# A change to a kernel

A Trainium2 kernel in raw Bass. Each change is traced through the code before it is run; then its result is given, and at the end why.

## The inputs

From the reference program:

~~~python
kernel_name = 'mk_gnn_preln_d2_gnn_r8_ed3b66'
~~~

The reference program's inputs, by name, type and shape:

~~~text
x: float32 [12500, 128]
src: int32 [200000]
dst: int32 [200000]
edge_attr_3: float32 [200000, 3]
edge_attr_64: float32 [200000, 64]
edge_weight: float32 [200000]
L0_gnn_W1: float32 [320, 128]
L0_gnn_b1: float32 [128]
L0_gnn_ln_g: float32 [128]
L0_gnn_ln_b: float32 [128]
L0_gnn_W2: float32 [128, 128]
L0_gnn_b2: float32 [128]
L0_gnn_gate_w: float32 [64, 1]
L0_gnn_gate_b: float32 [1]
L0_gnn_W_ih: float32 [384, 128]
L0_gnn_b_ih: float32 [384]
L0_gnn_W_hh: float32 [384, 128]
L0_gnn_b_hh: float32 [384]
L1_gnn_W_up0: float32 [32, 32]
L1_gnn_W_up1: float32 [32, 32]
L1_gnn_mlp_w0: float32 [8, 64]
L1_gnn_mlp_b0: float32 [64]
L1_gnn_mlp_w1: float32 [64, 64]
L1_gnn_mlp_b1: float32 [64]
L1_gnn_mlp_w2: float32 [64, 128]
L1_gnn_mlp_b2: float32 [128]
L1_gnn_W_out0: float32 [64, 32]
L1_gnn_W_out1: float32 [64, 32]
~~~

## The kernel

This version passes the check below. Parts that the changes do not touch are left out, as marked.

~~~python
import concourse.bass as bass
from concourse import mybir
from contextlib import ExitStack
import math
F32 = mybir.dt.float32
BF16 = mybir.dt.bfloat16
I32 = mybir.dt.int32
ALU = mybir.AluOpType
ACT = mybir.ActivationFunctionType
AX = mybir.AxisListType
P = 128
D = 128
ED = 64
TILES = 4
GROUP = TILES * P
QUAD = 4 * P
# ... lines 17 to 20 left out
MUL = 32
NB = 8
HID = 64
# ... lines 24 to 31 left out
def layout(N, E):
    NP = -(-(N + 1 + P) // QUAD) * QUAD
    NG = -(-E // GROUP)
    NG = -(-NG // UNROLL) * UNROLL
    windows = N // P + 1
    J = -(-(NG * windows + UNROLL) // P)
    return NP, NG, J
def program(nc, io, N, E):
    NP, NG, J = layout(N, E)
# ... lines 41 to 57 left out
        def sb(name, shape, dt):
            return ctx.enter_context(nc.sbuf_tensor(name, shape, dt))
        keep = {
            "agg": sb("agg", [P, 2, NP], F32),
            "nodes": sb("nodes", [P, NP], F32),
# ... lines 63 to 77 left out
def node_tables(nc, io, dram, keep, NP, NG, J):
    agg, nodes, iota, ident, eps, ctl = (keep[k] for k in ("agg", "nodes", "iota", "ident", "eps", "ctl"))
    PG = NG // BATCH
    C = NG * GROUP // P
    NQ = NP // QUAD
    LAG, PEEL = 6, 12
    with ExitStack() as ctx:
        def sb(name, shape, dt):
            return ctx.enter_context(nc.sbuf_tensor("tables_" + name, shape, dt))
        def pb(name):
            return ctx.enter_context(nc.psum_tensor("tables_" + name, [P, 4, D], F32))
        def sem(name):
            return ctx.enter_context(nc.semaphore("tables_" + name))
# ... lines 91 to 125 left out
        vec = agg[:, 1, 0:3 * C].rearrange("p (c k) -> p c k", k=3)
# ... lines 127 to 133 left out
        w_in, centred, chain, zeroed = sem("w_in"), sem("centred"), sem("chain"), sem("zeroed")
        x_in = [sem(f"x_in{s}") for s in range(SLOTS)]
        stored = [sem(f"stored{s}") for s in range(SLOTS)]
        joining = sem("joining")
        measured, moments, scaled, normed_s, turned, hT_ready = (sem(n) for n in (
            "measured", "moments", "scaled", "normed", "turned", "hT_ready"))
        kept, multiplied, a_ready = sem("kept"), sem("multiplied"), sem("a_ready")
        part0, rest0, part1, part2 = (sem(n) for n in ("part0", "rest0", "part1", "part2"))
        dst_in, edges_in = sem("dst_in"), sem("edges_in")
        spans_out, spans_in, steps_out, steps_in = (sem(n) for n in ("spans_out", "spans_in", "steps_out", "steps_in"))
        spans, listing, listed, items, iotas = (sem(n) for n in ("spans", "listing", "listed", "items", "iotas"))
        numbered = sem("numbered")
        squared, summed, rooted, inverted, unit = (sem(n) for n in ("squared", "summed", "rooted", "inverted", "unit"))
        clipped, shifted, bell = sem("clipped"), sem("shifted"), sem("bell")
        items_out, y_out = sem("items_out"), sem("y_out")
        emb_out = [sem("emb_out0"), sem("emb_out1")]
        block = ctx.enter_context(nc.Block())
        def after(q, n):
            return isinstance(q, int) and q == n
        @block.sync
        def _(sp):
            sp.dma_start(dst_rows, io["dst_flat"].rearrange("a (p q e) -> (a p) q e", p=PG, q=BATCH)).then_inc(dst_in, 16)
            sp.dma_start(wab[:], io["w1_nodes"]).then_inc(w_in, 16)
            sp.dma_start(b1[:, 0, :], io["b1"].broadcast_to([P, D])).then_inc(w_in, 16)
            sp.dma_start(gate_b[:], io["gate_b"].broadcast_to([P, 1])).then_inc(w_in, 16)
            sp.dma_start(ident[:], io["ident"]).then_inc(w_in, 16)
            def step(q, s):
                if has_quad(q, NQ):
                    if reached(q, SLOTS):
                        sp.wait_ge(normed_s, q - SLOTS + 1)
                    sp.dma_start(x[:, s], quad_rows(io["x"], q)).then_inc(x_in[s], 16)
# ... lines 165 to 170 left out
                if after(q, 3):
# ... lines 172 to 177 left out
                    sp.dma_start(lo0[:], dram["group_lo"][:, 0:1].broadcast_to([P, 1])).then_inc(spans_in, 16)
# ... lines 179 to 194 left out
            with sp.If(several == 1):
                sp.dma_start(end_all, dram["group_end"].broadcast_to([P, NG])).then_inc(steps_in, 16)
                sp.dma_start(step_all, dram["group_step"].broadcast_to([P, NG])).then_inc(steps_in, 16)
# ... lines 198 to 211 left out
        def _(dve):
# ... lines 213 to 226 left out
            dve.wait_ge(w_in, 64)
            nc.vector.tensor_reduce(means[:, 0:2], wab[:], AX.X, ALU.add)
            nc.vector.tensor_reduce(means[:, 2:3], b1[:], AX.X, ALU.add).then_inc(chain, 1)
            dve.wait_ge(chain, 1)
            nc.vector.tensor_scalar(means[:], means[:], 1.0 / D, None, ALU.mult).then_inc(chain, 1)
# ... lines 232 to 240 left out
            def step(q, s):
# ... lines 242 to 247 left out
                if has_quad(q - 3, NQ):
# ... lines 249 to 252 left out
                    nc.vector.tensor_tensor(a_out[:, z, :, 0:D], a_ps[v][:], b1[:].broadcast_to([P, 4, D]),
                                            ALU.add).then_inc(a_ready, 1)
# ... lines 255 to 269 left out
                if has_quad(q - 1, NQ):
                    r, z, v = q - 1, (s - 1) % SLOTS, (s - 1) % 2
                    dve.wait_ge(scaled, 2 * r + 2)
                    if reached(r, 2):
                        dve.wait_ge(turned, r - 1)
                    for t in range(4):
# ... lines 276 to 282 stand in the diff
                    nc.vector.tensor_scalar(dist, dist, 0.0, 1.0, ALU.max, ALU.min).then_inc(clipped, 1)
                    dve.wait_ge(clipped, 2)
                    nc.vector.tensor_tensor(dist, dist, far, ALU.add).then_inc(clipped, 1)
                if after(q, 2):
                    dve.wait_ge(spans_in, 48)
                    then(nc.vector.tensor_scalar(work_row[:], extra_row[:], 1.0, None, ALU.add))
                    then(nc.vector.tensor_tensor_scan(end_row[:], one[:].broadcast_to([1, NG]), work_row[:], 0.0, ALU.mult, ALU.add))
                    then(nc.vector.tensor_tensor(work_row[:], end_row[:], work_row[:], ALU.subtract))
                    then(nc.vector.scalar_tensor_tensor(out=work_row[:], in0=work_row[:], scalar=-float(P), in1=lo_row[:],
                                                        op0=ALU.mult, op1=ALU.add))
                    nc.vector.memset(step_row[0:1, NG - 1:NG], 0.0)
                    nc.vector.tensor_tensor(step_row[0:1, 0:NG - 1], work_row[0:1, 1:NG], work_row[0:1, 0:NG - 1], ALU.subtract)
                    then(nc.vector.tensor_scalar(total[0:1, 0:1], end_row[0:1, NG - 1:NG], -1.0, None, ALU.add))
# ... lines 296 to 299 left out
                if after(q, 6):
                    dve.wait_ge(rooted, 1)
                    nc.vector.tensor_scalar(norm, norm, 1e-12, 1.0 / SQ3, ALU.add, ALU.mult).then_inc(inverted, 1)
                    dve.wait_ge(inverted, 1)
                    nc.vector.reciprocal(norm, norm).then_inc(inverted, 1)
            over_quads(dve, step, NQ, LAG, PEEL)
            several = dve.value_load(ctl[0:1, 1:2], min_val=0, max_val=1)
            with dve.If(several == 1):
# ... lines 308 to 310 left out
                nc.vector.tensor_scalar(base_of, slot, float(P), lo0[:, 0:1], ALU.mult, ALU.add).then_inc(listing, 1)
                dve.wait_ge(listing, done[0] + 1)
                with dve.Fori(0, NG) as g:
                    nc.vector.tensor_scalar(passed, slot, end_all[:, bass.ds(g, 1)], step_all[:, bass.ds(g, 1)],
                                            ALU.is_ge, ALU.mult)
                    nc.vector.scalar_tensor_tensor(out=group_of, in0=slot, scalar=end_all[:, bass.ds(g, 1)],
                                                   in1=group_of, op0=ALU.is_ge, op1=ALU.add).then_inc(listing, 1)
                    dve.wait_ge(listing, 2 * g + done[0] + 2)
                    nc.vector.tensor_tensor(base_of, base_of, passed, ALU.add).then_inc(listing, 1)
# ... lines 320 to 322 left out
                nc.vector.tensor_scalar(base_of, base_of, -float(NP - P), None, ALU.add).then_inc(listing, 1)
                dve.wait_ge(listing, summed_all + 1)
                nc.vector.tensor_tensor(group_int, group_of, live, ALU.mult)
                nc.vector.tensor_tensor(base_of, base_of, live, ALU.mult).then_inc(listing, 1)
                dve.wait_ge(listing, summed_all + 2)
                nc.vector.tensor_scalar(base_int, base_of, float(NP - P), None, ALU.add)
                nc.vector.tensor_scalar(base_f, base_of, float(NP - P), None, ALU.add).then_inc(listing, 1)
# ... lines 330 to 332 left out
        def _(act):
            nc.scalar.preload_act_table_set("natural_log_exp_and_others")
            act.wait_ge(spans, 1)
            def step(q, s):
# ... lines 337 to 346 left out
                if has_quad(q, NQ):
                    v = s % 2
                    act.wait_ge(moments, q + 1)
                    nc.scalar.activation(rstd[:, v], mv[:, v, :, 1], ACT.Ln, bias=keep["eps"][:]).then_inc(scaled, 1)
                    act.wait_ge(scaled, 2 * q + 1)
                    nc.scalar.activation(rstd[:, v], rstd[:, v], ACT.Exp, scale=-0.5).then_inc(scaled, 1)
                if has_quad(q - 1, NQ):
# ... lines 354 to 359 left out
                    nc.scalar.copy(nodes[:, bass.ds(r * QUAD, QUAD)], hT[:, v]).then_inc(kept, 1)
                if after(q, 0):
                    act.dma_start(dist, io["edge_dist"]).then_inc(edges_in, 16)
                    act.dma_start(vec, io["edge_vec"]).then_inc(edges_in, 16)
                if after(q, 2):
                    act.wait_ge(edges_in, 32)
                    for k, square in enumerate((emb[:, 0, :], emb[:, 1, :], norm)):
                        last = nc.scalar.activation(square, vec[:, :, k], ACT.Square)
                    last.then_inc(squared, 1)
                if after(q, 4):
# ... lines 370 to 379 stand in the diff
                                             scale=float(NB - 1)).then_inc(shifted, 1)
                        act.wait_ge(shifted, b + 1)
                        nc.scalar.activation(emb[:, b % 2, :], emb[:, b % 2, :], ACT.Exp, bias=log_height[:], scale=-0.5).then_inc(bell, 1)
                        act.wait_ge(bell, b + 1)
                        act.dma_start(dram["emb_edges"][b:b + 1, :].rearrange("a (p c) -> (a p) c", p=P),
                                      emb[:, b % 2, :]).then_inc(emb_out[b % 2], 16)
            over_quads(act, step, NQ, LAG, PEEL)
        @block.gpsimd
        def _(pool):
# ... lines 389 to 392 left out
            nc.gpsimd.memset(agg[:, 0, :], 0.0).then_inc(zeroed, 1)
            def step(q, s):
# ... lines 395 to 398 left out
                if after(q, 2):
                    pool.wait_ge(squared, 1)
                    nc.gpsimd.tensor_tensor(norm, norm, emb[:, 0, :], ALU.add).then_inc(summed, 1)
                    pool.wait_ge(summed, 1)
                    nc.gpsimd.tensor_tensor(norm, norm, emb[:, 1, :], ALU.add).then_inc(summed, 1)
                if after(q, 7):
                    pool.wait_ge(inverted, 2)
                    nc.gpsimd.tensor_tensor(vec, vec, norm.unsqueeze(2).broadcast_to([P, C, 3]), ALU.mult).then_inc(unit, 1)
                    pool.wait_ge(unit, 1)
# ... lines 408 to 423 stand in the diff
                if has_quad(q - 2, NQ):
                    r, v = q - 2, s % 2
                    pe.wait_ge(hT_ready, r + 1)
                    if reached(r, 2):
# ... lines 428 to 442 left out
            over_quads(pe, step, NQ, LAG, PEEL)
# ... lines 444 to 451 left out
def load_pass(nc, engine, table, item, count, highest):
    return nc.values_load_multi_w_load_instructions(
        table[0:1, bass.ds(item, count)], engines=(engine,), min_val=0, max_val=highest,
# ... lines 455 to 465 left out
def quad_use(q, s):
    return q // SLOTS + 1 if isinstance(q, int) else (q - s) // SLOTS + 1
def has_quad(q, NQ):
    return not isinstance(q, int) or 0 <= q < NQ
def quad_rows(table, q):
    return table[bass.ds(q * QUAD, QUAD), :].rearrange("(t p) d -> p t d", p=P)
def stage(item, drained, lag):
    return drained < lag and reached(item, lag)
def gated_edges(nc, io, dram, keep, NP, NG, J):
    agg, iota, ident, ctl = keep["agg"], keep["iota"], keep["ident"], keep["ctl"]
    PRE = D + 1
    MIN_PASSES, MAX_PASSES = NG // UNROLL, P * J // UNROLL
    with ExitStack() as ctx:
        def sb(name, shape, dt):
            return ctx.enter_context(nc.sbuf_tensor("gated_" + name, shape, dt))
        def pb(name, shape):
            return ctx.enter_context(nc.psum_tensor("gated_" + name, shape, F32))
        def sem(name):
            return ctx.enter_context(nc.semaphore("gated_" + name))
        w_edge = sb("w_edge", [P, 2, PRE], F32)
        w_mean = sb("w_mean", [P, 2], F32)
        ln_g = sb("ln_g", [P, D], F32)
        ln_b = sb("ln_b", [P, 1, D], F32)
# ... lines 489 to 505 left out
        w_in, centred, chain = sem("w_in"), sem("centred"), sem("chain")
        meta_in, edge_in, gathered, base_in, started = (keep[k] for k in ("meta_in", "edge_in", "gathered", "base_in", "started"))
        by_edge_built, turned, by_node_built = sem("by_edge_built"), sem("turned"), sem("by_node_built")
        pre_mm, pre_summed, squares, logs, measured = (sem(n) for n in ("pre_mm", "pre_summed", "squares", "logs", "measured"))
        scaled, normed_s, gated, msg_ready, agg_mm, acc_done = (sem(n) for n in ("scaled", "normed", "gated", "msg_ready", "agg_mm", "acc_done"))
        block = ctx.enter_context(nc.Block())
        def use(item, u):
# ... lines 513 to 521 stand in the diff
                if u == 0:
                    loaded["group"] = load_pass(nc, mybir.EngineType.SP, dram["item_group"], w, UNROLL, NG - 1)
                    loaded["base"] = load_pass(nc, mybir.EngineType.SP, dram["item_base"], w, UNROLL, NP - P)
                g, first = loaded["group"][u], loaded["base"][u]
                if u % BATCH == 0:
                    if reached(w, UNROLL):
                        sp.wait_ge(by_edge_built, w - UNROLL + BATCH)
                    sp.dma_start(base[:, u:u + BATCH],
                                 dram["item_base_f"][0:1, bass.ds(w, BATCH)].broadcast_to([P, BATCH])).then_inc(base_in[u // BATCH], 16)
                if reached(w, UNROLL):
                    sp.wait_ge(pre_summed, w - UNROLL + 1)
                sp.dma_start(meta[:, u], io["meta"][bass.ds(g, 1)].rearrange("a p k -> (a p) k")).then_inc(meta_in[u], 16)
                sp.dma_start(feat[:, u], io["edge_feat"][bass.ds(g, 1)].rearrange("a p k -> (a p) k")).then_inc(edge_in[u], 16)
                if reached(w, BATCH):
                    sp.wait_ge(pre_mm, w - BATCH + 1)
                sp.dma_start(b_win[:, u % BATCH], dram["b_table"][bass.ds(first, P), :]).then_inc(edge_in[u], 16)
            over_items(sp, step, passes, 0)
        @block.gpsimd
        def _(pool):
            passes = pool.value_load(ctl[0:1, 0:1], min_val=MIN_PASSES - 1, max_val=MAX_PASSES - 1) + 1
            def step(w, u, drained):
# ... lines 543 to 546 left out
                for i in range(TILES):
                    nc.gpsimd.indirect_dma_start(
                        gath[:, u, i, :], None, dram["a_table"],
                        bass.IndirectOffsetOnAxis(ap=meta[:, u, i:i + 1], axis=0)).then_inc(gathered[u], 16)
            over_items(pool, step, passes, 0)
        @block.tensor
        def _(pe):
            passes = pe.value_load(ctl[0:1, 0:1], min_val=MIN_PASSES - 1, max_val=MAX_PASSES - 1) + 1
            pe.wait_ge(centred, 1)
            def step(w, u, drained):
# ... lines 557 to 564 left out
                if stage(w, drained, 5):
# ... lines 566 to 572 left out
                    for i in range(TILES):
                        last = nc.tensor.matmul(agg_ps[v][:, P:2 * P], gate[:, v, i:i + 1].broadcast_to([P, P]), by_edge[:, z, i, :],
# ... lines 575 to 595 left out
        def _(dve):
            passes = dve.value_load(ctl[0:1, 0:1], min_val=MIN_PASSES - 1, max_val=MAX_PASSES - 1) + 1
            dve.wait_ge(w_in, 48)
            nc.vector.tensor_reduce(w_mean[:], w_edge[:, :, 0:D], AX.X, ALU.add).then_inc(chain, 1)
            dve.wait_ge(chain, 1)
            nc.vector.tensor_scalar(w_mean[:], w_mean[:], 1.0 / D, None, ALU.mult).then_inc(chain, 1)
            dve.wait_ge(chain, 2)
            for half in range(2):
                last = nc.vector.tensor_scalar(w_edge[:, half, 0:D], w_edge[:, half, 0:D], w_mean[:, half:half + 1],
# ... lines 605 to 607 left out
            def step(w, u, drained):
                if u == 0:
                    loaded["first"] = load_pass(nc, mybir.EngineType.DVE, dram["sum_base"], w,
                                                UNROLL if drained < 0 else SUM_LAG, NP - P)
                if stage(w, drained, 3):
# ... lines 613 to 617 left out
                    nc.vector.tensor_tensor(
                        pre[:, v].rearrange("p (t h) d -> p t h d", h=2),
                        pre_ps[v][:, :, 0:2 * PRE].rearrange("p t (h d) -> p t h d", h=2),
                        gath[:, z].rearrange("p (t h) d -> p t h d", h=2), ALU.add).then_inc(pre_summed, 1)
                if stage(w, drained, 4):
# ... lines 623 to 626 left out
                    nc.vector.tensor_scalar(gate[:, v], gexp[:, v], 1.0, None, ALU.add).then_inc(gated, 1)
                    for i in range(TILES):
                        last = nc.vector.scalar_tensor_tensor(out=msg[:, v, i, :], in0=pre[:, v, i, 0:D],
                                                              scalar=rstd[:, v, i:i + 1], in1=ln_g[:],
                                                              op0=ALU.mult, op1=ALU.mult)
                    last.then_inc(scaled, 1)
                    dve.wait_ge(gated, 2 * r + 1)
                    nc.vector.reciprocal(gate[:, v], gate[:, v]).then_inc(gated, 1)
                    dve.wait_ge(scaled, r + 1)
                    nc.vector.tensor_tensor(msg[:, v], msg[:, v], ln_b[:].broadcast_to([P, TILES, D]),
                                            ALU.add).then_inc(normed_s, 1)
                if stage(w, drained, 0):
# ... lines 639 to 642 left out
                    nc.vector.scalar_tensor_tensor(
                        out=by_edge[:, u], in0=iota[:].unsqueeze(1).broadcast_to([P, TILES, P]), scalar=base[:, u:u + 1],
                        in1=meta[:, u, TILES:2 * TILES].unsqueeze(2).broadcast_to([P, TILES, P]),
                        op0=ALU.add, op1=ALU.is_equal).then_inc(by_edge_built, 1)
                if stage(w, drained, SUM_LAG):
                    r, v, first = w - SUM_LAG, u % 2, loaded["first"][u]
                    dve.wait_ge(agg_mm, r + 1)
                    if reached(r, 1):
                        dve.wait_ge(acc_done, r)
                    nc.vector.tensor_tensor(agg[:, :, bass.ds(first, P)], agg[:, :, bass.ds(first, P)],
                                            agg_ps[v][:, 0:2 * P].rearrange("p (c n) -> p c n", c=2), ALU.add).then_inc(acc_done, 1)
# ... lines 654 to 659 stand in the diff
                if stage(w, drained, 1):
                    r, v = w - 1, (u - 1) % 2
                    act.wait_ge(turned, r + 1)
                    if reached(r, 2):
                        act.wait_ge(pre_mm, r - 1)
# ... lines 665 to 692 left out
def gru_nodes(nc, io, dram, keep, NP):
    agg, ident, nodes = keep["agg"], keep["ident"], keep["nodes"]
    NQ = NP // QUAD
    UP = 1.0 / float(MUL) ** 0.5
    GRU_LAG, GRU_PEEL, UP_LAG, UP_PEEL = 4, 8, 2, 4
    with ExitStack() as ctx:
        def sb(name, shape, dt):
            return ctx.enter_context(nc.sbuf_tensor("gru_" + name, shape, dt))
        def pb(name):
            return ctx.enter_context(nc.psum_tensor("gru_" + name, [P, QUAD], F32))
        def sem(name):
            return ctx.enter_context(nc.semaphore("gru_" + name))
        w2 = sb("w2", [P, D], F32)
        b2 = sb("b2", [P, 1], F32)
        w_ih = sb("w_ih", [P, 3 * D], F32)
        w_hh = sb("w_hh", [P, 3 * D], F32)
        b_ih = sb("b_ih", [P, 3], F32)
        b_hh = sb("b_hh", [P, 3], F32)
        b_sum = sb("b_sum", [P, 3], F32)
        w_up = sb("w_up", [P, D], F32)
        x = sb("x", [P, SLOTS, 4, D], F32)
        mT = sb("mT", [P, 2, QUAD], F32)
        rT = sb("rT", [P, QUAD], F32)
        zT = sb("zT", [P, 2, QUAD], F32)
        nT = sb("nT", [P, 2, QUAD], F32)
        oT = sb("oT", [P, 2, QUAD], F32)
# ... lines 719 to 724 left out
        h2T = sb("h2T", [P, 2, QUAD], F32)
# ... lines 726 to 729 left out
        w_in, biases = sem("w_in"), sem("biases")
        x_in = [sem(f"x_in{s}") for s in range(SLOTS)]
        m_mm, m_copied, rz_mm, in_mm, rz_ready = (sem(n) for n in ("m_mm", "m_copied", "rz_mm", "in_mm", "rz_ready"))
        n_in, n_ready, diff, mixed, o_turned = (sem(n) for n in ("n_in", "n_ready", "diff", "mixed", "o_turned"))
        joining = sem("joining")
        x1_ready, measured, moments, noted, kept, rooted, inverted = (sem(n) for n in (
            "x1_ready", "measured", "moments", "noted", "kept", "rooted", "inverted"))
        normed, h_turned, h2T_ready, u_mm, u_ready = (sem(n) for n in ("normed", "h_turned", "h2T_ready", "u_mm", "u_ready"))
        u_stored = [sem(f"u_stored{s}") for s in range(SLOTS)]
        cleared = sem("cleared")
        block = ctx.enter_context(nc.Block())
        def flat(t):
# ... lines 742 to 748 stand in the diff
                    if reached(q, SLOTS):
                        sp.wait_ge(x1_ready, q - SLOTS + 1)
                    sp.dma_start(x[:, s], quad_rows(io["x"], q)).then_inc(x_in[s], 16)
            def up_step(q, s):
                if has_quad(q - 2, NQ):
# ... lines 754 to 762 left out
        def _(pe):
            pe.wait_ge(w_in, 16 * 7)
            def gru_step(q, s):
                if has_quad(q, NQ):
                    cols = bass.ds(q * QUAD, QUAD)
                    if reached(q, 1):
                        pe.wait_ge(m_copied, q)
                    nc.tensor.matmul(m_ps[:], w2[:], agg[:, 0, cols], start=True, stop=True).then_inc(m_mm, 1)
                if has_quad(q - 1, NQ):
                    r, v = q - 1, (s - 1) % 2
                    cols = bass.ds(r * QUAD, QUAD)
# ... lines 774 to 776 left out
                    for k, out in enumerate((r_ps, z_ps)):
                        nc.tensor.matmul(out[:], w_hh[:, k * D:(k + 1) * D], nodes[:, cols], start=True, stop=False)
                        nc.tensor.matmul(out[:], w_ih[:, k * D:(k + 1) * D], mT[:, v], start=False, stop=True).then_inc(rz_mm, 1)
                    if reached(r, 1):
                        pe.wait_ge(n_in, 2 * r)
                    nc.tensor.matmul(n_ps[:], w_hh[:, 2 * D:3 * D], nodes[:, cols], start=True, stop=True)
                    nc.tensor.matmul(i_ps[:], w_ih[:, 2 * D:3 * D], mT[:, v], start=True, stop=True).then_inc(in_mm, 1)
# ... lines 784 to 791 left out
            def up_step(q, s):
# ... lines 793 to 800 left out
                if has_quad(q - 2, NQ):
# ... lines 802 to 804 left out
                        pe.wait_ge(u_ready, r - 1)
                    for t in range(4):
                        last = nc.tensor.matmul(u_pair[v][:, t * P:(t + 1) * P], h2T[:, v, t * P:(t + 1) * P], w_up[:], start=True, stop=True)
                    last.then_inc(u_mm, 1)
            over_quads(pe, gru_step, NQ, GRU_LAG, GRU_PEEL)
# ... lines 810 to 815 stand in the diff
                    r, v = q - 2, s % 2
                    act.wait_ge(n_in, 2 * r + 2)
                    nc.scalar.activation(nT[:, v], nT[:, v], ACT.Tanh, bias=b_ih[:, 2:3]).then_inc(n_ready, 1)
                if has_quad(q - 1, NQ):
                    r, v = q - 1, (s - 1) % 2
# ... lines 821 to 846 left out
        def _(pool):
            def gru_step(q, s):
                if has_quad(q - 2, NQ):
                    r, v = q - 2, s % 2
                    pool.wait_ge(diff, r + 1)
                    nc.gpsimd.tensor_tensor(oT[:, v], oT[:, v], zT[:, v], ALU.mult).then_inc(mixed, 1)
                    pool.wait_ge(mixed, 2 * r + 1)
                    nc.gpsimd.tensor_tensor(oT[:, v], oT[:, v], nT[:, v], ALU.add).then_inc(mixed, 1)
            over_quads(pool, gru_step, NQ, GRU_LAG, GRU_PEEL)
            pool.wait_ge(m_copied, NQ)
            nc.gpsimd.memset(agg[:], 0.0).then_inc(cleared, 1)
            pool.wait_ge(cleared, 1)
        @block.vector
        def _(dve):
            dve.wait_ge(w_in, 16 * 7)
            nc.vector.tensor_tensor(b_sum[:], b_ih[:], b_hh[:], ALU.add).then_inc(biases, 1)
            def gru_step(q, s):
                if has_quad(q - 4, NQ):
# ... lines 865 to 869 left out
                    nc.vector.tensor_tensor(flat(x1[:, v]), flat(x[:, z]), o_ps[:], ALU.add).then_inc(x1_ready, 1)
# ... lines 871 to 877 left out
                    nc.vector.tensor_copy(nodes[:, bass.ds(r * QUAD, QUAD)], flat(x1[:, v])).then_inc(kept, 1)
# ... lines 879 to 885 left out
                if has_quad(q, NQ):
# ... lines 887 to 890 left out
                    nc.vector.scalar_tensor_tensor(out=mT[:, v], in0=agg[:, 1, bass.ds(q * QUAD, QUAD)], scalar=b2[:, 0:1],
                                                   in1=m_ps[:], op0=ALU.mult, op1=ALU.add).then_inc(m_copied, 1)
                if has_quad(q - 2, NQ):
# ... lines 894 to 897 left out
                    nc.vector.tensor_tensor(oT[:, v], nodes[:, bass.ds(r * QUAD, QUAD)], nT[:, v], ALU.subtract).then_inc(diff, 1)
                if has_quad(q - 4, NQ):
                    r, v = q - 4, s % 2
                    dve.wait_ge(moments, r + 1)
                    nc.vector.tensor_copy(mv_all[:, bass.ds(4 * r, 4), :], mv[:, v]).then_inc(noted, 1)
                if has_quad(q - 1, NQ):
# ... lines 904 to 908 left out
                    nc.vector.scalar_tensor_tensor(out=nT[:, v], in0=n_ps[:], scalar=b_hh[:, 2:3], in1=rT[:],
                                                   op0=ALU.add, op1=ALU.mult).then_inc(n_in, 1)
                    dve.wait_ge(n_in, 2 * r + 1)
                    nc.vector.tensor_tensor(nT[:, v], nT[:, v], i_ps[:], ALU.add).then_inc(n_in, 1)
            def up_step(q, s):
                if has_quad(q, NQ):
# ... lines 915 to 917 left out
                    for t in range(4):
                        last = nc.vector.tensor_scalar(h2[:, v, t, :], nodes[:, bass.ds(q * QUAD + t * P, P)],
                                                       mv_all[:, bass.ds(4 * q + t, 1), 0], rstd[:, bass.ds(4 * q + t, 1)],
                                                       ALU.subtract, ALU.mult)
# ... lines 922 to 928 left out
def tensor_edges(nc, io, dram, keep, NP, NG, J):
    agg, iota, ctl = keep["agg"], keep["iota"], keep["ctl"]
# ... lines 931 to 933 left out
    VEC = slice(MUL, 4 * MUL)
    with ExitStack() as ctx:
        def sb(name, shape, dt):
            return ctx.enter_context(nc.sbuf_tensor("tensor_" + name, shape, dt))
        def pb(name, shape):
            return ctx.enter_context(nc.psum_tensor("tensor_" + name, shape, F32))
        def sem(name):
            return ctx.enter_context(nc.semaphore("tensor_" + name))
        mlp0 = sb("mlp0", [P, P], F32)
        mlp1 = sb("mlp1", [P, P], F32)
        mlp2 = sb("mlp2", [P, 2 * D], F32)
        bias0 = sb("bias0", [P, 1], F32)
        bias1 = sb("bias1", [P, 1], F32)
        bias2 = sb("bias2", [1, 2 * D], F32)
# ... lines 948 to 959 left out
        prod = sb("prod", [P, TILES, 3, MUL], F32)
        dot = sb("dot", [P, TILES, MUL], F32)
# ... lines 962 to 965 left out
        w_in, cleared, split, ready = sem("w_in"), sem("cleared"), sem("split"), sem("ready")
        meta_in, edge_in, gathered, base_in, started = (keep[k] for k in ("meta_in", "edge_in", "gathered", "base_in", "started"))
        h0_mm, h0_ready, h1_mm, h1_ready, w_mm = (sem(n) for n in ("h0_mm", "h0_ready", "h1_mm", "h1_ready", "w_mm"))
        built, scal, prods, dots, msg_ready, agg_mm, acc_done = (sem(n) for n in ("built", "scal", "prods", "dots", "msg_ready", "agg_mm", "acc_done"))
        block = ctx.enter_context(nc.Block())
        def use(item, u):
# ... lines 972 to 981 stand in the diff
                    loaded["group"] = load_pass(nc, mybir.EngineType.SP, dram["item_group"], w, UNROLL, NG - 1)
                g = loaded["group"][u]
                if u % BATCH == 0:
                    if reached(w, UNROLL):
                        sp.wait_ge(built, w - UNROLL + BATCH)
                    sp.dma_start(base[:, u:u + BATCH],
                                 dram["item_base_f"][0:1, bass.ds(w, BATCH)].broadcast_to([P, BATCH])).then_inc(base_in[u // BATCH], 16)
# ... lines 989 to 994 stand in the diff
                    sp.dma_start(emb[half * NB:(half + 1) * NB, u],
                                 dram["emb_edges"][:, bass.ds(g * GROUP + half * HALF, HALF)]).then_inc(edge_in[u], 16)
            over_items(sp, step, passes, 0)
        @block.gpsimd
        def _(pool):
            passes = pool.value_load(ctl[0:1, 0:1], min_val=MIN_PASSES - 1, max_val=MAX_PASSES - 1) + 1
            meta_before = pool.snap(16 * passes)
            def step(w, u, drained):
# ... lines 1003 to 1006 left out
                for i in range(TILES):
                    nc.gpsimd.indirect_dma_start(
                        gath[:, u, i, :], None, dram["u_table"],
                        bass.IndirectOffsetOnAxis(ap=meta[:, u, i:i + 1], axis=0)).then_inc(gathered[u], 16)
            over_items(pool, step, passes, 0)
        @block.tensor
        def _(pe):
# ... lines 1014 to 1016 left out
            pe.wait_ge(w_in, 16 * 6)
            def step(w, u, drained):
                if stage(w, drained, 2):
# ... lines 1020 to 1023 left out
                    for t in range(2):
# ... lines 1025 to 1027 left out
                        last = nc.tensor.matmul(out, h1[:, v, t * P:(t + 1) * P], mlp2[:], start=False, stop=True)
                    last.then_inc(w_mm, 1)
                if stage(w, drained, 0):
# ... lines 1031 to 1033 left out
                    nc.tensor.matmul(h0_ps[:, 0:HALF], mlp0[:], emb[:, u], start=True, stop=True).then_inc(h0_mm, 1)
                if stage(w, drained, 1):
# ... lines 1036 to 1039 left out
                    nc.tensor.matmul(h1_ps[:, 0:HALF], mlp1[:], h0[:, v], start=True, stop=True).then_inc(h1_mm, 1)
                if stage(w, drained, 4):
# ... lines 1042 to 1045 left out
                    for c in range(2):
                        for i in range(TILES):
                            last = nc.tensor.matmul(agg_ps[a][:, c * P:(c + 1) * P],
                                                    msg[:, v, i, MUL + c * P:MUL + (c + 1) * P], by_edge[:, v, i, :],
                                                    start=(i == 0), stop=(i == TILES - 1))
                    last.then_inc(agg_mm, 1)
# ... lines 1052 to 1057 stand in the diff
                if stage(w, drained, 0):
                    v = u % 2
                    act.wait_ge(h0_mm, w + 1)
                    if reached(w, 2):
                        act.wait_ge(h1_mm, w - 1)
                    nc.scalar.activation(h0[:, v], h0_ps[:, 0:HALF], ACT.Silu, bias=bias0[:]).then_inc(h0_ready, 1)
                if stage(w, drained, 1):
# ... lines 1065 to 1068 left out
                    nc.scalar.activation(h1[:, v], h1_ps[:, 0:HALF], ACT.Silu, bias=bias1[:]).then_inc(h1_ready, 1)
            over_items(act, step, passes, 1)
        @block.vector
        def _(dve):
# ... lines 1073 to 1076 left out
            nc.vector.memset(emb[:], 0.0).then_inc(cleared, 1)
            nc.vector.memset(ones[:], 1.0)
            dve.wait_ge(w_in, 16 * 6)
            nc.vector.tensor_copy(bias2_part[:, 0, :], bias2[:]).then_inc(split, 1)
            dve.wait_ge(split, 1)
            nc.vector.tensor_tensor(bias2_rest[:], bias2[:], bias2_part[:, 0, :], ALU.subtract).then_inc(split, 1)
# ... lines 1083 to 1089 left out
            def step(w, u, drained):
                if u == 0:
                    loaded["first"] = load_pass(nc, mybir.EngineType.DVE, dram["sum_base"], w,
                                                UNROLL if drained < 0 else SUM_LAG, NP - P)
                if stage(w, drained, SUM_LAG):
# ... lines 1095 to 1098 left out
                    nc.vector.tensor_tensor(agg[:, :, bass.ds(first, P)], agg[:, :, bass.ds(first, P)],
                                            agg_ps[a][:, 0:2 * P].rearrange("p (c n) -> p c n", c=2), ALU.add).then_inc(acc_done, 1)
                if stage(w, drained, 3):
# ... lines 1102 to 1106 left out
                    nc.vector.scalar_tensor_tensor(
                        out=by_edge[:, v], in0=iota[:].unsqueeze(1).broadcast_to([P, TILES, P]), scalar=base[:, z:z + 1],
                        in1=meta[:, z, TILES:2 * TILES].unsqueeze(2).broadcast_to([P, TILES, P]),
                        op0=ALU.add, op1=ALU.is_equal).then_inc(built, 1)
# ... lines 1111 to 1113 left out
                    vec = g[:, :, VEC].rearrange("p i (c k) -> p i c k", c=3)
                    if reached(r, 1):
                        dve.wait_ge(dots, r)
                    nc.vector.tensor_tensor(prod[:], vec, y[:, z].unsqueeze(3).broadcast_to([P, TILES, 3, MUL]),
                                            ALU.mult).then_inc(prods, 1)
                    dve.wait_ge(w_mm, r + 1)
                    nc.vector.tensor_tensor(m[:, :, 0:2 * MUL].rearrange("p i (j k) -> p i j k", j=2),
                                            wt[:, :, 0:2 * MUL].rearrange("p i (j k) -> p i j k", j=2),
                                            g[:, :, 0:MUL].unsqueeze(2).broadcast_to([P, TILES, 2, MUL]), ALU.mult).then_inc(scal, 1)
                    dve.wait_ge(prods, r + 1)
# ... lines 1124 to 1133 stand in the diff
                    nc.vector.scalar_tensor_tensor(out=m[:, :, 2 * MUL:3 * MUL], in0=dot[:], scalar=1.0 / SQ3,
                                                   in1=wt[:, :, 2 * MUL:3 * MUL], op0=ALU.mult, op1=ALU.mult).then_inc(msg_ready, 1)
            over_items(dve, step, passes, SUM_LAG)
def output_nodes(nc, io, dram, keep, NP):
    agg, nodes = keep["agg"], keep["nodes"]
    NQ = NP // QUAD
    LAG, PEEL = 3, 4
    SCALE = 1.0 / (float(2 * MUL) ** 0.5 * 16.0)
    with ExitStack() as ctx:
        def sb(name, shape, dt):
# ... lines 1144 to 1157 stand in the diff
            sp.dma_start(w_out[:], io["w_out"]).then_inc(w_in, 16)
            def step(q, s):
                if has_quad(q - 3, NQ):
                    r, z = q - 3, (s - 3) % SLOTS
                    sp.wait_ge(out_ready, r + 1)
                    sp.dma_start(quad_rows(io["out"], r), out[:, z].rearrange("p (t d) -> p t d", d=D)).then_inc(stored[z], 16)
            over_quads(sp, step, NQ, LAG, PEEL)
# ... lines 1165 to 1168 left out
        def _(act):
            def step(q, s):
                if has_quad(q, NQ):
                    if reached(q, SLOTS):
                        act.wait_ge(out_mm, q - SLOTS + 1)
                    nc.scalar.copy(sums[:, s, 0], agg[:, 0, bass.ds(q * QUAD, QUAD)]).then_inc(copied[0], 1)
# ... lines 1175 to 1181 stand in the diff
                    for c in range(2):
                        pe.wait_ge(copied[c], r + 1)
                    if reached(r, SLOTS):
# ... lines 1185 to 1196 stand in the diff
                        dve.wait_ge(out_mm, q - SLOTS + 1)
                    nc.vector.tensor_copy(sums[:, s, 1], agg[:, 1, bass.ds(q * QUAD, QUAD)]).then_inc(copied[1], 1)
                if has_quad(q - 2, NQ):
                    r, z = q - 2, (s - 2) % SLOTS
# ... lines 1201 to 1208 stand in the diff
    import concourse.bacc as bacc
    from concourse.bass_utils import run_bass_kernel_spmd
    a = {k: np.asarray(v) for k, v in inputs.items()}
    N, E = a["x"].shape[0], a["src"].shape[0]
    NP, NG, J = layout(N, E)
    EP = NG * GROUP
    def padded(rows, n, value=0):
        out = np.full((n,) + rows.shape[1:], value, rows.dtype)
        out[:rows.shape[0]] = rows
        return out
    def by_tile(edges):
        v = edges.reshape(NG, 2, 2, P, -1)
        return np.ascontiguousarray(v.transpose(0, 3, 2, 1, 4)).reshape(NG, P, TILES, -1)
    src, dst = padded(a["src"], EP), padded(a["dst"], EP, N)
    feat = padded(a["edge_attr_64"], EP).reshape(NG, 2, GROUP // 2, ED)
    vec = by_tile(padded(a["edge_attr_3"], EP))
    w1 = a["L0_gnn_W1"]
    f32 = np.float32
    w1_edges = np.zeros((2, ED, 2, D + 1), f32)
    mlp0, mlp1 = np.zeros((P, 2, HID), f32), np.zeros((2, HID, 2, HID), f32)
    mlp2 = np.zeros((2, HID, 2, D), f32)
    order = [1, 0, 3, 2]
    w3 = a["L1_gnn_mlp_w2"].reshape(HID, 4, MUL)[:, order].reshape(HID, D)
    b3 = a["L1_gnn_mlp_b2"].reshape(4, MUL)[order].reshape(D)
    for half in range(2):
        w1_edges[half, :, half, 0:D] = w1[2 * D:]
        w1_edges[half, :, half, D] = a["L0_gnn_gate_w"][:, 0]
        mlp0[half * NB:(half + 1) * NB, half] = a["L1_gnn_mlp_w0"]
        mlp1[half, :, half] = a["L1_gnn_mlp_w1"]
# ... lines 1238 to 1250 stand in the diff
        "dst_flat": dst.reshape(1, EP),
        "edge_feat": feat.transpose(0, 1, 3, 2).reshape(NG, P, GROUP // 2),
        "edge_vec": vec.transpose(1, 0, 2, 3).reshape(P, NG * TILES, 3),
        "edge_dist": padded(a["edge_weight"], EP).reshape(P, EP // P),
        "ident": np.eye(P, dtype=f32),
        "w1_nodes": w1[:2 * D].reshape(2, D, D).transpose(1, 0, 2),
        "b1": a["L0_gnn_b1"].reshape(1, D),
        "w1_edges": w1_edges.reshape(P, 2, D + 1),
        "gate_b": a["L0_gnn_gate_b"].reshape(1, 1),
        "ln_g": a["L0_gnn_ln_g"].reshape(1, D),
        "ln_b": a["L0_gnn_ln_b"].reshape(1, D),
        "w2": a["L0_gnn_W2"],
        "b2": a["L0_gnn_b2"].reshape(D, 1),
        "w_ih": a["L0_gnn_W_ih"].T,
        "w_hh": a["L0_gnn_W_hh"].T,
        "b_ih": a["L0_gnn_b_ih"].reshape(3, D).T,
        "b_hh": a["L0_gnn_b_hh"].reshape(3, D).T,
        "w_up": w_up.reshape(D, D),
        "mlp0": mlp0.reshape(P, P),
        "mlp1": mlp1.reshape(P, P),
        "mlp2": mlp2.reshape(P, 2 * D),
# ... lines 1272 to 1278 stand in the diff
    io = {k: nc.dram_tensor(f"in_{k}", v.shape, mybir.dt.from_np(v.dtype), kind="ExternalInput").ap() for k, v in arrays.items()}
    io["out"] = nc.dram_tensor("out_nodes", (NP, D), F32, kind="ExternalOutput").ap()
    program(nc, io, N, E)
    result = run_bass_kernel_spmd(nc, [{f"in_{k}": v for k, v in arrays.items()}], core_ids=[0])
    return result.results[0]["out_nodes"][:N]
~~~

## The check

Each version is built for the chip and then run in the instruction-level simulator with its race detector on. The run must end, and the outputs must be finite and agree with the reference within bounds. A version can fail by a data race, a semaphore race, a deadlock, NaN or inf, wrong values, a read of memory that it has not written, or a refusal by the build. The simulator fills memory that was never written with NaN and refuses most reads of bytes that still belong to an earlier tile.

## Change 1, to the kernel above

~~~diff
--- before.py
+++ after.py
@@ -276,7 +276,7 @@
                         last = nc.vector.tensor_scalar(normed[:, v, t, :], x[:, z, t, :], mv[:, v, t, 0:1], rstd[:, v, t:t + 1],
                                                        ALU.subtract, ALU.mult)
                     last.then_inc(normed_s, 1)
-                if after(q, 3):
+                if after(q, 1):
                     dve.wait_ge(edges_in, 32)
                     nc.vector.tensor_scalar(far, dist, 1.0, 4.0, ALU.is_gt, ALU.mult).then_inc(clipped, 1)
                     dve.wait_ge(clipped, 1)
@@ -370,10 +370,11 @@
                     act.wait_ge(summed, 2)
                     nc.scalar.activation(norm, norm, ACT.Sqrt).then_inc(rooted, 1)
                     nc.scalar.preload_act_table_set("natural_log_exp_and_others")
+                if after(q, 3):
                     act.wait_ge(clipped, 3)
                     act.wait_ge(iotas, 1)
                 for b in range(NB):
-                    if after(q, 4 + b):
+                    if after(q, 3 + b):
                         if b >= 2:
                             act.wait_ge(emb_out[b % 2], 16 * (b // 2))
                         nc.scalar.activation(emb[:, b % 2, :], dist, ACT.Square, bias=centers[:, b:b + 1],
@@ -408,16 +409,14 @@
                     pool.dma_start(dram["y_edges"], vec.rearrange("p c k -> p (c k)")).then_inc(y_out, 16)
                 if after(q, PEEL - 1):
                     pool.wait_ge(y_out, 16)
-                    nc.gpsimd.memset(agg[:, 1, 0:4 * C], 0.0).then_inc(zeroed, 1)
-                if after(q, max(NQ - 1, PEEL)):
                     for out in emb_out:
                         pool.wait_ge(out, 16 * NB // 2)
-                    nc.gpsimd.memset(agg[:, 1, 4 * C:NP], 0.0).then_inc(zeroed, 1)
+                    nc.gpsimd.memset(agg[:, 1, :], 0.0).then_inc(zeroed, 1)
             over_quads(pool, step, NQ, LAG, PEEL)
             pool.wait_ge(normed_s, NQ)
             nc.gpsimd.iota(slot, [[1, J]], base=0, channel_multiplier=J, allow_small_or_imprecise_dtypes=True).then_inc(numbered, 1)
             pool.wait_ge(numbered, 1)
-            pool.wait_ge(zeroed, 3)
+            pool.wait_ge(zeroed, 2)
         @block.tensor
         def _(pe):
             def step(q, s):
@@ -513,9 +512,6 @@
             return item // UNROLL + 1 if isinstance(item, int) else (item - u) // UNROLL + 1
         @block.sync
         def _(sp):
-            sp.dma_start(w_edge[:], io["w1_edges"]).then_inc(w_in, 16)
-            sp.dma_start(ln_g[:], io["ln_g"].broadcast_to([P, D])).then_inc(w_in, 16)
-            sp.dma_start(ln_b[:, 0, :], io["ln_b"].broadcast_to([P, D])).then_inc(w_in, 16)
             passes = sp.value_load(ctl[0:1, 0:1], min_val=MIN_PASSES - 1, max_val=MAX_PASSES - 1) + 1
             loaded = {}
             def step(w, u, drained):
@@ -654,6 +650,9 @@
             over_items(dve, step, passes, SUM_LAG)
         @block.scalar
         def _(act):
+            act.dma_start(w_edge[:], io["w1_edges"]).then_inc(w_in, 16)
+            act.dma_start(ln_g[:], io["ln_g"].broadcast_to([P, D])).then_inc(w_in, 16)
+            act.dma_start(ln_b[:, 0, :], io["ln_b"].broadcast_to([P, D])).then_inc(w_in, 16)
             nc.scalar.preload_act_table_set("natural_log_exp_and_others")
             passes = act.value_load(ctl[0:1, 0:1], min_val=MIN_PASSES - 1, max_val=MAX_PASSES - 1) + 1
             def step(w, u, drained):
@@ -742,7 +741,7 @@
             return t.rearrange("p t d -> p (t d)")
         @block.sync
         def _(sp):
-            for tile, name in ((w2, "w2"), (b2, "b2"), (w_ih, "w_ih"), (w_hh, "w_hh"), (b_ih, "b_ih"), (b_hh, "b_hh"), (w_up, "w_up")):
+            for tile, name in ((w2, "w2"), (b2, "b2"), (w_ih, "w_ih"), (w_hh, "w_hh")):
                 sp.dma_start(tile[:], io[name]).then_inc(w_in, 16)
             def gru_step(q, s):
                 if has_quad(q, NQ):
@@ -810,6 +809,8 @@
             over_quads(pe, up_step, NQ, UP_LAG, UP_PEEL)
         @block.scalar
         def _(act):
+            for tile, name in ((b_ih, "b_ih"), (b_hh, "b_hh"), (w_up, "w_up")):
+                act.dma_start(tile[:], io[name]).then_inc(w_in, 16)
             act.wait_ge(biases, 1)
             def gru_step(q, s):
                 if has_quad(q - 2, NQ):
@@ -972,10 +973,7 @@
             return item // UNROLL + 1 if isinstance(item, int) else (item - u) // UNROLL + 1
         @block.sync
         def _(sp):
-            for tile, name in ((mlp0, "mlp0"), (mlp1, "mlp1"), (mlp2, "mlp2"), (bias0, "mlp_b0"), (bias1, "mlp_b1"), (bias2, "mlp_b2")):
-                sp.dma_start(tile[:], io[name]).then_inc(w_in, 16)
             passes = sp.value_load(ctl[0:1, 0:1], min_val=MIN_PASSES - 1, max_val=MAX_PASSES - 1) + 1
-            sp.wait_ge(cleared, 1)
             loaded = {}
             def step(w, u, drained):
                 if u == 0:
@@ -989,6 +987,8 @@
                 if reached(w, UNROLL):
                     sp.wait_ge(msg_ready, w - UNROLL + 1)
                 sp.dma_start(meta[:, u], io["meta"][bass.ds(g, 1)].rearrange("a p k -> (a p) k")).then_inc(meta_in[u], 16)
+                if isinstance(w, int) and w == 0:
+                    sp.wait_ge(cleared, 1)
                 sp.dma_start(y[:, u].rearrange("p i k -> p (i k)"),
                              dram["y_edges"][:, bass.ds(g * (TILES * 3), TILES * 3)]).then_inc(edge_in[u], 16)
                 for half in range(2):
@@ -1052,6 +1052,8 @@
             over_items(pe, step, passes, SUM_LAG)
         @block.scalar
         def _(act):
+            for tile, name in ((mlp0, "mlp0"), (mlp1, "mlp1"), (mlp2, "mlp2"), (bias0, "mlp_b0"), (bias1, "mlp_b1"), (bias2, "mlp_b2")):
+                act.dma_start(tile[:], io[name]).then_inc(w_in, 16)
             passes = act.value_load(ctl[0:1, 0:1], min_val=MIN_PASSES - 1, max_val=MAX_PASSES - 1) + 1
             act.wait_ge(w_in, 16 * 6)
             def step(w, u, drained):
@@ -1124,10 +1126,11 @@
                     if reached(r, 1):
                         dve.wait_ge(msg_ready, r)
                     nc.vector.tensor_reduce(dot[:], prod[:].rearrange("p i c k -> p i k c"), AX.X, ALU.add).then_inc(dots, 1)
-                    nc.vector.tensor_tensor(m[:, :, 3 * MUL:6 * MUL].rearrange("p i (c k) -> p i c k", c=3), vec,
+                    by_component = m[:, :, 3 * MUL:9 * MUL].rearrange("p i (c j k) -> p i j c k", c=3, j=2)
+                    nc.vector.tensor_tensor(by_component[:, :, 0], vec,
                                             wt[:, :, 3 * MUL:4 * MUL].unsqueeze(2).broadcast_to([P, TILES, 3, MUL]), ALU.mult)
                     dve.wait_ge(scal, r + 1)
-                    nc.vector.tensor_tensor(m[:, :, 6 * MUL:9 * MUL].rearrange("p i (c k) -> p i c k", c=3),
+                    nc.vector.tensor_tensor(by_component[:, :, 1],
                                             m[:, :, 0:MUL].unsqueeze(2).broadcast_to([P, TILES, 3, MUL]),
                                             y[:, z].unsqueeze(3).broadcast_to([P, TILES, 3, MUL]), ALU.mult)
                     dve.wait_ge(dots, r + 1)
@@ -1144,14 +1147,14 @@
             return ctx.enter_context(nc.sbuf_tensor("final_" + name, shape, dt))
         def sem(name):
             return ctx.enter_context(nc.semaphore("final_" + name))
-        w_out = sb("w_out", [P, 2, D], F32)
+        w_out = sb("w_out", [P, 2, D // 2], F32)
         sums = sb("sums", [P, SLOTS, 2, QUAD], F32)
         out = sb("out", [P, SLOTS, QUAD], F32)
         out_ps = [ctx.enter_context(nc.psum_tensor(f"final_out_ps{i}", [P, QUAD], F32)) for i in range(SLOTS)]
         w_in = sem("w_in")
         stored = [sem(f"stored{s}") for s in range(SLOTS)]
         copied = [sem("copied0"), sem("copied1")]
-        out_mm, out_ready = sem("out_mm"), sem("out_ready")
+        scaled, out_mm, out_ready = sem("scaled"), sem("out_mm"), sem("out_ready")
         block = ctx.enter_context(nc.Block())
         @block.sync
         def _(sp):
@@ -1175,7 +1178,7 @@
             over_quads(act, step, NQ, LAG, PEEL)
         @block.tensor
         def _(pe):
-            pe.wait_ge(w_in, 16)
+            pe.wait_ge(scaled, 1)
             def step(q, s):
                 if has_quad(q - 1, NQ):
                     r, z = q - 1, (s - 1) % SLOTS
@@ -1185,12 +1188,14 @@
                         pe.wait_ge(out_ready, r - SLOTS + 1)
                     for t in range(4):
                         for c in range(2):
-                            last = nc.tensor.matmul(out_ps[z][:, t * P:(t + 1) * P], sums[:, z, c, t * P:(t + 1) * P], w_out[:, c, :],
-                                                    start=(c == 0), stop=(c == 1))
+                            last = nc.tensor.matmul(out_ps[z][:, t * P + c * D // 2:t * P + (c + 1) * D // 2],
+                                                    sums[:, z, c, t * P:(t + 1) * P], w_out[:, c, :], start=True, stop=True)
                     last.then_inc(out_mm, 1)
             over_quads(pe, step, NQ, LAG, PEEL)
         @block.vector
         def _(dve):
+            dve.wait_ge(w_in, 16)
+            nc.vector.tensor_scalar(w_out[:], w_out[:], SCALE, None, ALU.mult).then_inc(scaled, 1)
             def step(q, s):
                 if has_quad(q, NQ):
                     if reached(q, SLOTS):
@@ -1201,8 +1206,12 @@
                     dve.wait_ge(out_mm, r + 1)
                     if reached(r, SLOTS):
                         dve.wait_ge(stored[z], 16 * (quad_use(r, z) - 1))
-                    nc.vector.scalar_tensor_tensor(out=out[:, z], in0=out_ps[z][:], scalar=SCALE, in1=nodes[:, bass.ds(r * QUAD, QUAD)],
-                                                   op0=ALU.mult, op1=ALU.add).then_inc(out_ready, 1)
+                    new, sums_out = (y.rearrange("p (t d) -> p t d", t=4) for y in (out[:, z], out_ps[z][:]))
+                    old = nodes[:, bass.ds(r * QUAD, QUAD)].rearrange("p (t d) -> p t d", t=4)
+                    nc.vector.tensor_tensor(new[:, :, 0:MUL], sums_out[:, :, 0:MUL], old[:, :, 0:MUL], ALU.add)
+                    nc.vector.tensor_tensor(new[:, :, MUL:D].rearrange("p t (k c) -> p t c k", c=3),
+                                            sums_out[:, :, MUL:D].rearrange("p t (c k) -> p t c k", c=3),
+                                            old[:, :, MUL:D].rearrange("p t (k c) -> p t c k", c=3), ALU.add).then_inc(out_ready, 1)
             over_quads(dve, step, NQ, LAG, PEEL)
 def kernel(**inputs):
     import numpy as np
@@ -1238,13 +1247,14 @@
         mlp2[half, :, half] = w3
     w_up = np.zeros((D, 4, MUL), f32)
     w_up[0:MUL, 0] = a["L1_gnn_W_up0"]
-    w_out = np.zeros((8, MUL, D), f32)
-    w_out[0, :, 0:MUL] = a["L1_gnn_W_out0"][0:MUL]
-    w_out[1, :, 0:MUL] = a["L1_gnn_W_out0"][MUL:]
+    w_out = np.zeros((2, 2, 2, MUL, 2, MUL), f32)
+    w_out[0, 0, 0, :, 0] = a["L1_gnn_W_out0"][0:MUL]
+    w_out[0, 0, 1, :, 0] = a["L1_gnn_W_out0"][MUL:]
     for c in range(3):
         w_up[MUL + c::3, 1 + c] = a["L1_gnn_W_up1"]
-        w_out[2 + c, :, MUL + c::3] = a["L1_gnn_W_out1"][MUL:]
-        w_out[5 + c, :, MUL + c::3] = a["L1_gnn_W_out1"][0:MUL]
+        pair, half = divmod(1 + c, 2)
+        w_out[pair, half, 0, :, half] = a["L1_gnn_W_out1"][MUL:]
+        w_out[pair, half, 1, :, half] = a["L1_gnn_W_out1"][0:MUL]
     arrays = {
         "x": padded(a["x"], NP),
         "meta": np.concatenate([by_tile(src), by_tile(dst)], axis=2)[..., 0],
@@ -1272,7 +1282,7 @@
         "mlp_b0": np.concatenate([a["L1_gnn_mlp_b0"]] * 2).reshape(P, 1),
         "mlp_b1": np.concatenate([a["L1_gnn_mlp_b1"]] * 2).reshape(P, 1),
         "mlp_b2": np.concatenate([b3, b3]).reshape(1, 2 * D),
-        "w_out": w_out.reshape(2, P, D).transpose(1, 0, 2),
+        "w_out": w_out.reshape(2, P, D // 2).transpose(1, 0, 2),
     }
     arrays = {k: np.ascontiguousarray(v) for k, v in arrays.items()}
     nc = bacc.Bacc("TRN2", target_bir_lowering=False, num_devices=1)
~~~

### Trace

1. Hunks in order.
- H1: the DVE clip of `dist` (`far`, `clipped`, `edges_in`) moves from q=3 to q=1.
- H2: ACT's waits on `clipped`, `iotas` move to q=3; the `emb` bell loop runs at q=3+b, not 4+b (`emb`, `shifted`, `bell`, `emb_out`).
- H3: Pool's two memsets of `agg[:, 1]` merge into one at q=PEEL-1=11; `zeroed` ends at 2.
- H4/H5: `w_edge`, `ln_g`, `ln_b` loads move from SP to ACT (`w_in`).
- H6/H7: three GRU weight loads move to ACT.
- H8/H9/H10: six MLP loads move to ACT; `sp.wait_ge(cleared, 1)` moves into step w=0.
- H11: message columns 96..287 are interleaved as (c j k).
- H12 to H15: `w_out` becomes [P,2,64]; new semaphore `scaled`; eight single matmuls per `out_ps[z]`; two output adds.
- H16/H17: host layout of `w_out`.

2. H1. Can DVE at q=1 block for ever on `dve.wait_ge(edges_in, 32)`? ACT issues the `dist` and `vec` loads in `after(q, 0)`, behind `act.wait_ge(spans, 1)` and `act.wait_ge(moments, 1)` for quad 0. The normalising at DVE q=1 already waits on `scaled >= 2`, which ACT gives in the same step 0, just above those two DMAs. No printed wait lies between, so no cycle. `clipped` still counts 1, 2, 3.

3. H2, who uses `emb`. At q=2 ACT writes the squares: `for k, square in enumerate((emb[:, 0, :], emb[:, 1, :], norm))`, then `squared` becomes 1. Pool at q=2 reads both halves:
`nc.gpsimd.tensor_tensor(norm, norm, emb[:, 0, :], ALU.add).then_inc(summed, 1)`, then `pool.wait_ge(summed, 1)`, then the same with `emb[:, 1, :]`, giving `summed` = 2.
The bell loop reuses the halves: `nc.scalar.activation(emb[:, b % 2, :], dist, ACT.Square, ...)`.

4. Old order on ACT. At q=4, `act.wait_ge(summed, 2)` came first, then Sqrt, the `clipped`/`iotas` waits, and then b=0. So both Pool reads had completed before the first overwrite.

5. New order on ACT, by hand.
- q=3: quad work, `wait_ge(clipped, 3)`, `wait_ge(iotas, 1)`, b=0 writes `emb[:, 0, :]`; b<2, so no `emb_out` wait.
- q=4: `wait_ge(summed, 2)`, Sqrt, b=1 writes `emb[:, 1, :]`, which is ordered after Pool's read.
- q=5: b=2 waits `emb_out[0] >= 16`.
- q=8: b=5 waits `emb_out[1] >= 32`.
- q=10: b=7 waits `emb_out[1] >= 48`; both end at 64.
Does any wait ahead of b=0 follow Pool's read of `emb[:, 0, :]`?
- `clipped` = 3 comes from DVE at q=1 and depends only on `edges_in`.
- `iotas` is one count, for constants; its increment is in lines left out. Pool's printed q=2 adds increment only `summed`.
- `moments >= 4` comes from DVE on quad 3. The printed DVE lines wait on `scaled`, `turned`, `edges_in`, `spans_in`, and first on `rooted` at q=6; none names `summed`.
- The only printed waits on `summed` are Pool's own and ACT's at q=4.
Pool lines 395 to 398 and ACT lines 337 to 346 are left out. In Pool's step they stand above the q=2 block, so an increment there that follows the read comes from Pool's step 3 or later; the printed lines give no such chain.
The Trainium skill, "Trainium Architecture — The Big Picture", says the engines run in parallel and synchronise only through semaphores. Finding: ACT's write of `emb[:, 0, :]` at q=3 and Pool's read of it at q=2 have no ordering: write after read across engines.

6. H3. At q=11 Pool waits `y_out >= 16` and each `emb_out >= 16 * 8 // 2 = 64`. The last bell now issues at ACT q=10, which is the reason for the shift. ACT reaching q=10 needs Pool at most through earlier steps on the printed lines, so no cycle shows. Those waits follow the last reads of `vec`, `norm`, `dist` and `emb`; `far` is last read before `clipped` = 3, which ACT waited on. Increments of `zeroed`: line 393 and this memset, 2, matching `wait_ge(zeroed, 2)`. Which other scratch views lie in `agg[:, 1]` is left out.

7. H4 to H10. The moved loads have equal dtypes on both sides as before, and the Trainium skill, "DMA: Bandwidth & Descriptors", says ACT issues plain HWDGE copies like SP. Totals are unchanged: 3×16 = 48, (4+3)×16 = 112, 6×16 = 96, and the printed waits ask for the full totals, so mixed increments cannot meet them early. In the GRU, ACT issues its loads before `act.wait_ge(biases, 1)`; DVE gives `biases` after `w_in >= 112`. Acyclic.
`cleared` guards `memset(emb[:], 0.0)`. The new wait stands above the `emb` DMAs of w=0; `base` and `meta`, now ahead of it, are not cleared. It fires only for an integer w; `reached(w, UNROLL)` and `use` handle integer items, while `over_items` itself is left out.

8. H11 with H16. The matmuls read `msg` columns 32..159 (pair 0) and 160..287 (pair 1). Pair 0 rows: two scalar blocks, then c=0 j=0, c=0 j=1. Pair 1: c=1 j=0,1, then c=2 j=0,1. Host: `divmod(1,2)` = (0,1), `divmod(2,2)` = (1,0), `divmod(3,2)` = (1,1), rows (half, j, k). j=0 is the old `vec` term with `W_out1[MUL:]`, j=1 the `y` term with `W_out1[0:MUL]`, as in the old rows 2+c and 5+c. Size: 2·128·64, reshaped to (2, P, 64). The operands keep three free dims. Layout agrees.

9. H12 to H14. `c * D // 2` is 0 or 64; the outputs are columns t·128+0..63 and +64..127 of one 512-column bank. All have `start=True, stop=True`. The Trainium skill, "PSUM — Partial Sum Buffer", says a first matmul clears bits, not data, so packed non-accumulating outputs survive. PE waits `scaled >= 1`, incremented by the in-place scale, which waits `w_in >= 16`.

10. H15. PSUM columns per t: 0..31 scalar, then c=0, 1, 2 blocks, read as (c k); `new` and `old` are viewed (k c), the old `MUL + c::3` layout. Each add has one PSUM input, and the two write disjoint columns. `out_ready` rides on the second add only; the first is an earlier instruction in the same strict FIFO queue of VectorE, and older code in the block is not relied on here. A small risk remains in how completion of the first add is judged.

11. Weighing. The unordered pair in step 5 lies in the first phase, `node_tables`, at ACT q=3, ahead of every later hunk. The missing order exists on every schedule, whichever access lands first; wrong `norm` values would follow only if the write wins. The other hunks close on printed counts and layouts. Forecast: the race detector should report ACT's write of `emb[:, 0, :]` against Pool's read.

Verdict before the run: it fails with a data race (chance of passing: 7 in 100).

### Result

The version failed with a data race.

~~~text
RaceCondition: Single-core race (core 0)
WRITE(agg) without proper synchronization with prior op READ(agg) which is Pool instruction #10, but this WRITE is only synchronized with Pool instructions through #8.
Prior Instruction I-1271 :  PL TensorTensor wait:S[tables_squared]>=1 out=[dt.float32@agg_set+17504:[[25600, 128], [1, 1568]]] in=[dt.float32@agg_set+17504:[[25600, 128], [1, 1568]], dt.float32@agg_set+22208:[[25600, 128], [1, 1568]]] op=AluOpType.add  update:S[tables_summed]++1
Current Instruction I-941 : ACT Activation wait:S[tables_iotas]>=1 out=[dt.float32@agg_set+22208:[[25600, 128], [1, 1568]]] in=[dt.float32@agg_set+19072:[[25600, 128], [1, 1568]], dt.float32@tables_centers_set:[[8, 128], [1, 1]], 7, 0] func=ActivationFunctionType.Square  update:S[tables_shifted]++1
Prior Instruction Traceback:
  File
~~~

## Trying a fix

Step 5 found this fault. WRITE is ACT I-941, the b=0 Square on `emb[:, 0, :]` (offset 22208); READ is Pool I-1271, instruction #10, beyond the synchronised #8. The message is cut at the traceback. The read's own count, `summed` 1, must precede ACT's q=3 write.

~~~diff
--- before.py
+++ after.py
@@ -372,4 +372,5 @@
                     nc.scalar.preload_act_table_set("natural_log_exp_and_others")
                 if after(q, 3):
+                    act.wait_ge(summed, 1)
                     act.wait_ge(clipped, 3)
                     act.wait_ge(iotas, 1)
~~~

Pool's first add completes before `summed` reaches 1, so the b=0 write now follows the read; b=1 still follows `summed` 2. Pool's add needs `squared`, given by ACT at q=2, so no printed cycle arises, though Pool lines 395 to 398 are left out. No count changes. The remaining risk is a fault in a later hunk that this race hid, such as the output adds or the merged memset; their printed orders and layouts close, so a pass is likely. Chance of passing: 87 in 100.

The patched version passed the check.

The run confirms the added order: with `act.wait_ge(summed, 1)` ahead of b=0 the detector is quiet and the kernel ends with right values; the patched version was not run on a chip. The patch cures the fault with the one count that the read needs. It gives up the overlap of ACT's b=0 work with Pool's first add. No run tested the other hunks alone.

## Why change 1 failed

The rule is the one that step 5 cites from the Trainium skill, "Trainium Architecture — The Big Picture": engines run in parallel and are ordered only through semaphores. Before the change, `act.wait_ge(summed, 2)` at q=4 stood above b=0 and covered both Pool reads. A chip is exposed too: if Pool lags, `norm` takes the bell's squared term or its exponential instead of a squared `vec` component, and `y_edges` is wrong (not run).

The trace in hindsight. Step 5 decided it, naming the pair that the message reports. One clause there is false: `clipped` "depends only on `edges_in`"; at q=1 DVE first passes `dve.wait_ge(scaled, 2 * r + 2)`, value 2. That gives no order after Pool's add, so the finding stands.

Step 5 rested on left-out Pool and ACT lines and on the unseen `iotas` increment; the detector's report settles that no chain covers the read. Step 6 rested on unseen scratch views, step 7 on `over_items`. The patched version keeps the merged memset, the moved `cleared` wait and step 10's single `out_ready` increment, so the check accepts them together; on a chip, not run.

To carry over. When a step on one engine is moved earlier in a staged loop and it overwrites scratch that another engine reads, list the waits that stood above it before, and check that a wait above its new place still follows the reader's completion, directly or through a chain of counts.
